# A change to a kernel

A Trainium2 kernel in raw Bass. Each change is traced through the code before it is run; then its result is given, and at the end why.

## The inputs

From the reference program:

~~~python
kernel_name = 'mk_xattn_ffn_d2_seqx_r4_30d0ad'
~~~

The reference program's inputs, by name, type and shape:

~~~text
x: float32 [4, 1024, 256]
ctx_768: float32 [4, 77, 192]
L0_xattn_Wq: float32 [256, 1024]
L0_xattn_Wk: float32 [192, 1024]
L0_xattn_Wv: float32 [192, 1024]
L0_xattn_Wo: float32 [1024, 256]
L0_xattn_bo: float32 [256]
L0_ffn_gate_w: float32 [8, 256]
L0_ffn_W1: float32 [8, 384, 256]
L0_ffn_W2: float32 [8, 256, 192]
L0_ffn_Ws1: float32 [768, 256]
L0_ffn_Ws2: float32 [256, 384]
L1_xattn_Wq: float32 [256, 256]
L1_xattn_bq: float32 [256]
L1_xattn_Wk: float32 [192, 256]
L1_xattn_bk: float32 [256]
L1_xattn_Wv: float32 [192, 256]
L1_xattn_bv: float32 [256]
L1_xattn_Wo: float32 [256, 256]
L1_xattn_bo: float32 [256]
L1_xattn_ln_gamma: float32 [256]
L1_xattn_ln_beta: float32 [256]
L1_ffn_weight: float32 [256, 256]
L1_ffn_bias: float32 [256]
~~~

## The kernel

This version passes the check below. Parts that the changes do not touch are left out, as marked.

~~~python
from contextlib import ExitStack
import concourse.bass as bass
from concourse import mybir
ALU = mybir.AluOpType
ACT = mybir.ActivationFunctionType
AX_X = mybir.AxisListType.X
F32 = mybir.dt.float32
F32R = mybir.dt.float32r
BF16 = mybir.dt.bfloat16
I32 = mybir.dt.int32
ds = bass.ds
P = 128
D = 256
DC = D // P
B, N = 4, 1024
T = B * N
TB = 512
TJ = TB // P
NBLK = T // TB
# ... lines 20 to 28 left out
def f32(ap):
    return ap.bitcast(F32)
# ... lines 31 to 46 left out
def ffn_scales(dve, limit, scale_row, amax, done):
# ... lines 48 to 51 left out
    dve.reciprocal(limit[:, 0:1], limit[:, 0:1]).then_inc(done, 1)
# ... lines 53 to 55 left out
    dve.reciprocal(limit[:, 1:2], limit[:, 0:1]).then_inc(done, 1)
# ... lines 57 to 69 left out
HK = H0 * KEYS
# ... lines 71 to 85 left out
def attention0_weights(nc, g, w, xd, ctx):
    sb = lambda name, shape, dt: ctx.enter_context(nc.sbuf_tensor(name, shape, dt))
# ... lines 88 to 98 left out
    with ExitStack() as tmp:
        t = lambda name, shape, dt: tmp.enter_context(nc.sbuf_tensor(name, shape, dt))
        sem = lambda name: tmp.enter_context(nc.semaphore(name))
# ... lines 102 to 111 left out
        bank = [tmp.enter_context(nc.psum_tensor(f"w0_bank{i}", [P, 512], F32)) for i in range(8)]
# ... lines 113 to 116 left out
        ident_zero, ident_done, bd_zero, consts = sem("ident_zero"), sem("ident_done"), sem("bd_zero"), sem("consts")
# ... lines 118 to 129 left out
        with nc.Block() as block:
            @block.sync
            def _(sp):
# ... lines 133 to 136 left out
                sp.dma_start(g["x"][:, 0, :, :], w["x"][0, 0:TB, :].rearrange("(p j) d -> p j d", j=TJ)).then_inc(x0_in, 16)
# ... lines 138 to 140 left out
                sp.dma_start(g["x"][:, 1, :, :], w["x"][0, TB:N, :].rearrange("(p j) d -> p j d", j=TJ)).then_inc(x_in, 16)
# ... lines 142 to 148 left out
            def _(gp):
# ... lines 150 to 154 left out
                gp.memset(g["minus_half"][:, :], -0.5).then_inc(consts, 1)
                gp.memset(g["half"][:, :], 0.5)
                gp.memset(g["eps"][:, :], LN_EPS).then_inc(consts, 1)
# ... lines 158 to 161 left out
                gp.wait_ge(consts, 2)
# ... lines 163 to 165 left out
            def _(act):
                for c in range(CC):
                    act.wait_ge(ctx_mm, c + 1)
                    act.activation(ctxT[0][:, c, :], bank_of(c)[0:CP, 0:CK], ACT.Copy).then_inc(ctx_hi, 1)
                act.wait_ge(wk_in, 16)
                act.activation(wk[0][:, :, :], wks[:, :, :], ACT.Copy).then_inc(w_hi, 1)
                act.wait_ge(fqT_mm, 1)
                act.activation(g["ffn_wqT"][:, :, :], turned[:, :].rearrange("p (c o) -> p c o", c=DC), ACT.Copy).then_inc(fqT_out, 1)
                act.wait_ge(wv_in, 16)
                act.activation(wv[0][:, :, :], wvs[:, :, :], ACT.Copy).then_inc(w_hi, 1)
                for p in range(PAIRS):
                    act.wait_ge(k_mm, p + 1)
                    act.activation(g["kT"][:, p, :], bank_of(K_USE + p)[:, 0:CK], ACT.Copy).then_inc(k_out, 1)
                act.wait_ge(k_out, PAIRS)
                act.wait_ge(bd_zero, 1)
                for half in range(2):
                    dst, src = keys_diagonal(0, half)
                    act.activation(dst, src, ACT.Copy).then_inc(kbd_hi, 1)
                for a in range(PAIRS // 2):
                    act.wait_ge(wq_mm, a + 1)
                    act.activation(g["wqT"][0][:, 2 * a:2 * (a + 1), :], bank_of(Q_USE + a)[:, :].rearrange("p (a d) -> p a d", a=2),
                                   ACT.Copy, scale=DH0 ** -0.5).then_inc(wq_hi, 1)
                act.wait_ge(wo_in, 16)
                act.activation(g["wo"][0][:, :, :], wos[:, :, :], ACT.Copy).then_inc(wo_hi, 1)
                for p in range(PAIRS):
                    act.wait_ge(v_mm, p + 1)
                    act.activation(g["vT"][:, p, :], bank_of(V_USE + p)[:, 0:CK], ACT.Copy).then_inc(v_out, 1)
                    if p in (4, 5):
                        dc = p - 4
                        act.wait_ge(xT_mm, dc + 1)
                        act.activation(g["xnT0"][0][:, dc, :], bank_of(X_USE + dc)[:, :], ACT.Copy).then_inc(xT_hi, 1)
            @block.vector
            def _(dve):
# ... lines 199 to 213 left out
                dve.tensor_tensor(fq[:, :, :], fq[:, :, :], fe[:, :, :], ALU.subtract).then_inc(fq_step, 1)
                for c in range(CC):
                    dve.wait_ge(ctx_hi, c + 1)
                    dve.tensor_tensor(ctxT[1][:, c, :], bank_of(c)[0:CP, 0:CK], f32(ctxT[0][:, c, :]),
                                      ALU.subtract).then_inc(ctx_lo, 1)
                for n, (dst, src) in enumerate(((wk, wks), (wv, wvs))):
                    dve.wait_ge(w_hi, n + 1)
                    dve.tensor_tensor(dst[1][:, :, :], src[:, :, :], f32(dst[0][:, :, :]), ALU.subtract).then_inc(w_lo, 1)
# ... lines 222 to 232 left out
                for a in range(PAIRS // 2):
                    dve.wait_ge(wq_hi, a + 1)
                    pair2 = slice(2 * a, 2 * (a + 1))
                    dve.scalar_tensor_tensor(g["wqT"][1][:, pair2, :], bank_of(Q_USE + a)[:, :].rearrange("p (a d) -> p a d", a=2),
                                             DH0 ** -0.5, f32(g["wqT"][0][:, pair2, :]), ALU.mult, ALU.subtract).then_inc(wq_lo, 1)
# ... lines 238 to 322 left out
def attention0(nc, g):
    with ExitStack() as ctx:
        sb = lambda name, shape, dt: ctx.enter_context(nc.sbuf_tensor(name, shape, dt))
        sem = lambda name: ctx.enter_context(nc.semaphore(name))
# ... lines 327 to 330 left out
        prob = [sb(f"prob{s}", [P, HK], F32) for s in range(2)]
# ... lines 332 to 335 left out
        tr = [ctx.enter_context(nc.psum_tensor(f"tr0_{s}", [P, 512], F32)) for s in range(2)]
# ... lines 337 to 373 left out
        with nc.Block() as block:
# ... lines 375 to 412 left out
            def _(act):
                def diagonals(b, kind):
                    for half in range(2):
                        r, *dst = diagonal(0, half)
                        act.activation(dst[kind], (g["kT"], g["vT"])[kind][r, :, ds(b * KEYS, KEYS)], ACT.Copy).then_inc(bd_hi, 1)
                def split_x(b, blk, dc):
                    act.wait_ge(tr_mm, transpose_use0(b, "x", blk, dc) + 1)
                    act.activation(xnT[blk][0][:, dc, :], tr_of("x", blk, dc)[:, :], ACT.Copy).then_inc(tr_hi, 1)
                def split_p(b, t, gr):
# ... lines 422 to 425 left out
                    act.activation(probT[t % 2][0][:, c0:c0 + n, :], tr_of("p", t, gr)[:, 0:n * P].rearrange("p (c q) -> p c q", q=P),
                                   ACT.Copy).then_inc(tr_hi, 1)
                def exps(b, t, k):
# ... lines 429 to 433 left out
                    for n, h in enumerate(range(BANK_HEAD0[k], BANK_HEAD0[k] + BANK_HEADS[k])):
                        last = act.activation(prob[t % 2][:, h * KEYS:(h + 1) * KEYS],
# ... lines 436 to 438 left out
                def split_m(b, n):
                    act.wait_ge(prep_mm, b * PREP_USES + n + 1)
                    dc, p0, np = M_GROUPS[n]
                    act.activation(m[0][:, dc, p0 * PAIR_COLS:(p0 + np) * PAIR_COLS], prep_bank[n][:, 0:np * PAIR_COLS],
                                   ACT.Copy).then_inc(prep_hi, 1)
                def split_u(b, q):
                    n, c = M_USES + q, 2 * q
                    act.wait_ge(prep_mm, b * PREP_USES + n + 1)
                    act.activation(u[0][:, c:c + 2, :], prep_bank[n][:, :].rearrange("p (c d) -> p c d", d=D),
                                   ACT.Copy).then_inc(prep_hi, 1)
# ... lines 449 to 491 left out
            def _(dve):
                def diagonals(b, kind):
                    for half in range(2):
                        r, *hi = diagonal(0, half)
                        r, *lo = diagonal(1, half)
                        dve.wait_ge(bd_hi, b * 4 + kind * 2 + half - 1)
                        dve.tensor_tensor(lo[kind], (g["kT"], g["vT"])[kind][r, :, ds(b * KEYS, KEYS)], f32(hi[kind]),
                                          ALU.subtract).then_inc(bd_lo, 1)
                def stats_of(b, blk):
                    layer_norm_stats(dve, x_tile(b, blk), stats, mean_var, mv_ready)
                def norm_of(b, blk):
                    dve.wait_ge(rstd_ready, b * BPB + blk)
                    for j in range(TJ):
                        last = dve.tensor_scalar(xn[:, j, :], x_tile(b, blk)(j), mean_var[:, j, 0:1], rstd[:, j:j + 1],
                                                 ALU.subtract, ALU.mult)
                    last.then_inc(xn_ready, 1)
                def split_x(b, blk, dc):
                    dve.wait_ge(tr_hi, transpose_use0(b, "x", blk, dc) + 1)
                    dve.tensor_tensor(xnT[blk][1][:, dc, :], tr_of("x", blk, dc)[:, :], f32(xnT[blk][0][:, dc, :]), ALU.subtract).then_inc(tr_lo, 1)
                def split_p(b, t, gr):
                    c0, n = TR_GROUPS[gr]
                    dve.wait_ge(tr_hi, transpose_use0(b, "p", t, gr) + 1)
                    dve.tensor_tensor(probT[t % 2][1][:, c0:c0 + n, :], tr_of("p", t, gr)[:, 0:n * P].rearrange("p (c q) -> p c q", q=P),
                                      f32(probT[t % 2][0][:, c0:c0 + n, :]), ALU.subtract).then_inc(tr_lo, 1)
# ... lines 516 to 518 left out
                def sums(b, t, k):
# ... lines 520 to 522 left out
                    dve.reciprocal(row_inv[t % 2][:, heads(k)], row_sum[:, heads(k)]).then_inc(inv_ready, 1)
                def split_m(b, n):
                    dve.wait_ge(prep_hi, b * PREP_USES + n + 1)
                    dc, p0, np = M_GROUPS[n]
                    c = slice(p0 * PAIR_COLS, (p0 + np) * PAIR_COLS)
                    dve.tensor_tensor(m[1][:, dc, c], prep_bank[n][:, 0:np * PAIR_COLS], f32(m[0][:, dc, c]),
                                      ALU.subtract).then_inc(prep_lo, 1)
                def split_u(b, q):
                    n, c = M_USES + q, 2 * q
                    dve.wait_ge(prep_hi, b * PREP_USES + n + 1)
                    dve.tensor_tensor(u[1][:, c:c + 2, :], prep_bank[n][:, :].rearrange("p (c d) -> p c d", d=D),
                                      f32(u[0][:, c:c + 2, :]), ALU.subtract).then_inc(prep_lo, 1)
# ... lines 535 to 605 left out
            def _(pe):
# ... lines 607 to 617 left out
                def transpose_p(b, t, gr):
# ... lines 619 to 621 left out
                    for c in range(c0, c0 + nch):
                        w = min(P, HK - c * P)
                        last = pe.transpose(tr_of("p", t, gr)[0:w, (c - c0) * P:(c - c0 + 1) * P], prob[t % 2][:, c * P:c * P + w], g["ident"][:, :])
# ... lines 625 to 667 left out
                def outputs(b, t, chunks=range(KCH)):
# ... lines 669 to 674 left out
                    for c in chunks:
                        rows = min(P, HK - c * P)
                        for q, (i, k) in enumerate(HI_LO_PASSES):
                            last = pe.matmul(acc[t % 2][:, 0:D], probT[t % 2][i][0:rows, c, :], u[k][0:rows, c, :],
# ... lines 679 to 731 left out
HALF = HH * KEYS
C3 = -(-HALF // P)
NORM_EPS = 1e-12
NC3 = DC * C3
# ... lines 736 to 738 left out
A_ROWS, A_SUMS = HA * DH3, HA
B_ROWS, B_SUMS = DC * HB * DH3, DC * HB
# ... lines 741 to 744 left out
SUM_ROWS = [A_ROWS] * DC + [B_ROWS]
SUM_COLS = [A_SUMS] * DC + [B_SUMS]
SUM_AT = [32 * i for i in range(DC + 1)]
SUM_END = SUM_AT[-1] + SUM_COLS[-1]
SPREAD_AT = 0
HEAD_ROWS_AT = SPREAD_AT + C3 * P
SUM_SPREAD_AT = HEAD_ROWS_AT + HALF
ROW_HEAD_AT = SUM_SPREAD_AT + sum(SUM_ROWS)
OSUM_AT = ROW_HEAD_AT + C3 * HH
CONST_COLS = OSUM_AT + TB
def attention1_constants(g):
    consts = g["consts"]
# ... lines 757 to 762 stand in the diff
E, H2 = 8, 192
NS = 2
TOP_K = 2
# ... lines 766 to 776 left out
def experts(nc, g, w, xd):
    with ExitStack() as ctx:
        sb = lambda name, shape, dt: ctx.enter_context(nc.sbuf_tensor(name, shape, dt))
        pb = lambda name: ctx.enter_context(nc.psum_tensor(name, [P, 512], F32))
# ... lines 781 to 786 left out
        stage = [g["consts"][:, i * 4 * D:(i + 1) * 4 * D] for i in range(STAGES)]
        xn = [sb(f"xn1_{s}", [P, TJ, D], F32) for s in range(XN_BUFS)]
        xnT = [[sb(f"xnT1_{s}_{i}", [P, DC, TB], F32R) for i in range(2)] for s in range(2)]
# ... lines 790 to 793 left out
        before, rank = sb("before", [P, E, E], F32), sb("rank", [P, TJ, E], F32)
# ... lines 795 to 811 left out
        gated = [sb(f"gated{s}", [P, TB], F32) for s in range(2)]
        hid = [sb(f"hid{s}", [P, TB], F32) for s in range(3)]
        hidT = [[sb(f"hidT{s}_{i}", [P, TB], F32R) for i in range(2)] for s in range(3)]
        py, pg = [pb(f"py{s}") for s in range(2)], [pb(f"pg{s}") for s in range(2)]
# ... lines 816 to 828 left out
        LAST = NBLK - 1
# ... lines 830 to 837 left out
        def piece(n, i):
            kind, *at = PIECES[n]
            if kind == "ws1":
                return ws1[i][:, at[0], :, :, :].rearrange("p s c h -> p (s c h)")
            if kind == "ws2":
                return ws2[i][:, :, :].rearrange("p c d -> p (c d)")
            if kind == "w1":
                return w1[i][:, at[0], at[1]:at[1] + 2, :].rearrange("p e h -> p (e h)")
            return (w2a if kind == "w2a" else w2b)[i][:, at[0]:at[0] + 4, :].rearrange("p e d -> p (e d)")
# ... lines 847 to 850 left out
        def stage_count(n):
            return 16 * sum(stage_loads(k) for k in range(n % STAGES, n + 1, STAGES))
# ... lines 853 to 896 left out
        def pe_up(pe, n, c):
            if SHARED * n + c >= 2:
                pe.wait_ge(s["hid_done"], SHARED * n + c - 1)
            bank = up_bank(n, c)
            for yg, out in ((0, py), (1, pg)):
                for q, (i, k) in enumerate(HI_LO_PASSES):
                    for dc in range(DC):
                        last = pe.matmul(out[bank][:, :], ws1[i][:, dc, yg, c, :], xnT[n % 2][k][:, dc, :],
# ... lines 905 to 944 left out
        def pe_tile_down(pe, i, expert):
# ... lines 946 to 949 left out
            one = lambda tile, rows: tile[rows, ds(expert, 1), :].rearrange("p a d -> p (a d)")
            whole = slice(0, P)
# ... lines 952 to 964 left out
        def act_split_x(act, n, dc):
# ... lines 966 to 968 left out
            act.activation(xnT[n % 2][0][:, dc, :], turned(n, dc)[:, :], ACT.Copy).then_inc(s["tr_hi"], 1)
        def act_silu(act, n, c):
            bank = up_bank(n, c)
# ... lines 972 to 974 left out
            act.activation(gated[bank][:, :], pg[bank][:, :], ACT.Silu).then_inc(s["silu_done"], 1)
        def act_weights(act, n):
            act.wait_ge(stage_in[n % STAGES], stage_count(n))
            act.activation(piece(n, 0), staged(n), ACT.Copy).then_inc(s["w_hi"], 1)
        def act_hidden(act, n, c):
# ... lines 980 to 982 left out
            act.activation(hidT[c][0][:, :], hid[c][:, :], ACT.Copy).then_inc(s["hid_hi"], 1)
        def act_block(act, n):
            for c in range(SHARED):
# ... lines 986 to 995 left out
                if c < 2 and FIRST_ROUTED + 2 * n + c < len(PIECES):
                    act_weights(act, FIRST_ROUTED + 2 * n + c)
                if c == 0 and n + 2 <= LAST:
                    act_normalize(act, n + 2)
        def act_tile_split(act, i):
            act.wait_ge(s["xT_mm"], i + 1)
            act.activation(xtT[i % 2][0], xT_bank[i % 2][:, 0:D].rearrange("p (c q) -> p c q", q=P), ACT.Copy).then_inc(s["xT_hi"], 1)
# ... lines 1003 to 1005 left out
        def act_tile_hidden(act, i):
            act.wait_ge(s["hT_mm"], i + 1)
            act.activation(hTa[i % 2][0], pg[i % 2][:, 0:P], ACT.Copy)
            act.activation(hTb[i % 2][0:REST, :], pg[i % 2][0:REST, P:2 * P], ACT.Copy).then_inc(s["hT_hi"], 1)
# ... lines 1010 to 1014 left out
        def dve_split_x(dve, n, dc):
            dve.wait_ge(s["tr_hi"], DC * n + dc + 1)
            dve.tensor_tensor(xnT[n % 2][1][:, dc, :], turned(n, dc)[:, :], f32(xnT[n % 2][0][:, dc, :]), ALU.subtract).then_inc(s["tr_lo"], 1)
# ... lines 1018 to 1052 left out
        def dve_hidden(dve, n, c):
            bank = up_bank(n, c)
# ... lines 1055 to 1057 left out
            dve.tensor_tensor(hid[c][:, :], py[bank][:, :], gated[bank][:, :], ALU.mult).then_inc(s["hid_done"], 1)
        def dve_weights(dve, n):
            dve.wait_ge(s["w_hi"], n + 1)
            dve.tensor_tensor(piece(n, 1), staged(n), f32(piece(n, 0)), ALU.subtract).then_inc(s["w_lo"], 1)
# ... lines 1062 to 1067 left out
        def dve_low(dve, n, c):
            dve.wait_ge(s["hid_hi"], SHARED * n + c + 1)
            dve.tensor_tensor(hidT[c][1][:, :], hid[c][:, :], f32(hidT[c][0][:, :]), ALU.subtract).then_inc(s["hid_lo"], 1)
# ... lines 1071 to 1098 left out
        def dve_list(dve):
            step = lambda k: dve.wait_ge(s["list_step"], k)
            dve.wait_ge(s["slot_step"], SLOT_STEPS * NBLK)
            dve.tensor_tensor(count[:, :], base[0:1, :], region0[:, :], ALU.subtract).then_inc(s["list_step"], 1)
# ... lines 1103 to 1128 left out
        def dve_tile_split(dve, i):
            dve.wait_ge(s["xT_hi"], i + 1)
            dve.tensor_tensor(xtT[i % 2][1], xT_bank[i % 2][:, 0:D].rearrange("p (c q) -> p c q", q=P), f32(xtT[i % 2][0]), ALU.subtract).then_inc(s["xT_lo"], 1)
# ... lines 1132 to 1134 left out
        def dve_tile_hidden(dve, i):
            dve.wait_ge(s["hT_hi"], i + 1)
            dve.tensor_tensor(hTa[i % 2][1], pg[i % 2][:, 0:P], f32(hTa[i % 2][0]), ALU.subtract)
            dve.tensor_tensor(hTb[i % 2][REST:P, :], pg[i % 2][0:REST, P:2 * P], f32(hTb[i % 2][0:REST, :]), ALU.subtract).then_inc(s["hT_lo"], 1)
# ... lines 1139 to 1143 left out
        def dve_route_shift(dve):
# ... lines 1145 to 1147 left out
            dve.tensor_tensor(logit[:, :, :, :], logit[:, :, :, :], gmax[:, :, :].unsqueeze(3).to_broadcast([P, NBLK, TJ, E]),
                              ALU.subtract).then_inc(s["shifted"], 1)
        def dve_route_weights(dve):
# ... lines 1151 to 1157 left out
            dve.reciprocal(gmax[:, :, :], gsum[:, :, :]).then_inc(s["weight_step"], 1)
# ... lines 1159 to 1175 left out
        def gp_constants(gp):
            gp.wait_ge(s["w_lo"], len(PIECES))
            ones_at = [g["spread"][:, 0:HALF], g["row_head"][:, :, :], g["head_rows"][:, :, :]] + [tile[:, :] for tile in g["spread_sum"]]
# ... lines 1179 to 1181 left out
            gp.memset(g["osum"][:, :], 1.0)
# ... lines 1183 to 1186 left out
            for tile, rows, at in zip(ones_at[3:], SUM_ROWS, SUM_AT):
                selections.append((tile, ((DH3 * at, -DH3, [[1, rows]]), (DH3 - 1 - DH3 * at, DH3, [[-1, rows]]))))
# ... lines 1189 to 1196 left out
        with nc.Block() as block:
            @block.sync
            def _(sp):
                def load_piece(n):
                    kind, *at = PIECES[n]
                    if n >= STAGES:
                        sp.wait_ge(s["w_lo"], n - STAGES + 1)
                    if kind == "ws1":
                        src = w["L0_ffn_Ws1"][at[0] * P:(at[0] + 1) * P, :]
                    elif kind == "ws2":
                        src = w["L0_ffn_Ws2"].rearrange("(c p) d -> p c d", p=P)
                    elif kind == "w1":
                        src = w["L0_ffn_W1"][at[0] * P:(at[0] + 1) * P, at[1]:at[1] + 2, :].rearrange("p e h -> p (e h)")
                    elif kind == "w2a":
                        src = w["L0_ffn_W2"][0:P, at[0]:at[0] + 4, :].rearrange("p e d -> p (e d)")
                    else:
                        src = w["L0_ffn_W2"][P:H2, at[0]:at[0] + 4, :].rearrange("p e d -> p (e d)")
# ... lines 1214 to 1275 left out
            def _(act):
                act.wait_ge(s["filled"], 3)
                act.activation(ones[:, :], ones_f[:, :], ACT.Copy).then_inc(s["const_ready"], 1)
                act.wait_ge(s["shaped"], 1)
                act.activation(earlier[:, :], earlier_f[:, :], ACT.Copy).then_inc(s["const_ready"], 1)
                act.wait_ge(s["gw_in"], 16)
                act.activation(gate[:, :, 0, :], gate_in[:, :, :], ACT.Copy).then_inc(s["gw_hi"], 1)
                act_normalize(act, 0)
                act_weights(act, 0)
                act_split_x(act, 0, 0)
                act_weights(act, 1)
                act_split_x(act, 0, 1)
                act_normalize(act, 1)
                act_weights(act, 2)
# ... lines 1290 to 1309 left out
            def _(dve):
# ... lines 1311 to 1314 left out
                dve.tensor_tensor(gate[:, :, 1, :], gate_in[:, :, :], f32(gate[:, :, 0, :]), ALU.subtract).then_inc(s["gw_lo"], 1)
# ... lines 1316 to 1390 left out
BIAS_AT = (0, 32, 64)
BIAS_END = BIAS_AT[-1] + 1
BIAS_STEPS = 3 * len(BIAS_AT)
def attention1(nc, g, w, xd, out):
    with ExitStack() as ctx:
        sb = lambda name, shape, dt: ctx.enter_context(nc.sbuf_tensor(name, shape, dt))
        pb = lambda name: ctx.enter_context(nc.psum_tensor(name, [P, 512], F32))
# ... lines 1398 to 1406 left out
        xnT = [sb(f"xnT3_{i}", [P, DC, TB], F32R) for i in range(2)]
# ... lines 1408 to 1411 left out
        qp, qres = [sb(f"qp{s}", [P, TJ, D], F32) for s in range(2)], [sb(f"qres{s}", [P, TJ, D], F32) for s in range(2)]
        qn = sb("qn", [P, TJ, D], F32)
        ssq, qinv = sb("ssq", [P, TJ], F32), sb("qinv", [P, TJ], F32)
# ... lines 1415 to 1421 stand in the diff
        score = [pb(f"score3_{s}") for s in range(2)]
        acc = [pb(f"acc3_{j}") for j in range(DC + 1)]
        tr, proj, wide = pb("tr3"), pb("proj3"), pb("wide3")
        names = ("mv_ready", "eps_done", "rstd_ready", "shift_ready", "xn_ready", "tr_mm", "tr_hi", "tr_lo", "proj_mm", "proj_out", "ssq_done", "root_done",
                 "qn_ready", "qres_ready", "kbd_ready", "score_mm", "exp_done", "pv_mm",
                 "sums_out", "acc_out", "oinv_ready", "wide_mm", "oT_ready", "y_mv", "y_eps", "y_rstd", "y_gamma", "beta_added",
# ... lines 1428 to 1433 left out
        ctxs = early(0, slice(0, B * CTX))[0:KEYS].rearrange("k (b c) -> k b c", c=CTX)
        wks, wvs = (early(1, slice(n * DC * D, (n + 1) * DC * D))[0:CP].rearrange("p (c d) -> p c d", d=D) for n in range(2))
        wqs = early(2, slice(0, DC * D)).rearrange("p (c d) -> p c d", d=D)
        bk, bv = early(2, slice(DC * D, DC * D + D)), early(2, slice(DC * D + D, DC * D + 2 * D))
        k_rows, k_squares, v_rows = (g["xf"][0:KEYS, 3 + n, :, :] for n in range(3))
        ctxT = [kbd[i][0:CP, :, :, :].rearrange("p f h k -> p (f h k)")[:, 0:CC * CK].rearrange("p (c k) -> p c k", k=CK) for i in range(2)]
        halves = lambda tile: [tile[0:CP, n, :].rearrange("p (c d) -> p c d", d=D) for n in range(2)]
        wk, wv = halves(qT[1][0]), halves(qT[1][1])
# ... lines 1442 to 1449 stand in the diff
        quarter = lambda m: flat(y)[0:1, m * D:(m + 1) * D]
        bias_part, scale_row = quarter(0), quarter(1).rearrange("o (i p) -> o i p", p=P)
        bias_piece = [flat(y)[0:1, 2 * D + m * P:2 * D + (m + 1) * P].bitcast(BF16) for m in range(len(BIAS_AT))]
        v = [routed[m // 2][:, m % 2, :, :].rearrange("p j d -> p (j d)") for m in range(V_BUFS)]
        e = [flat(tile) for tile in (qp[0], qp[1], qres[0])]
        half16 = lambda tile, m: flat(tile)[:, m * TB:(m + 1) * TB].bitcast(BF16)
# ... lines 1456 to 1458 left out
        ffn_acc, small = [score[0], score[1], acc[2], wide], tr
        ffn_names = ("bias_in", "small_mm", "limit_done", "v_ready", "e_ready", "m_ready", "t_done", "q_ready",
                     "tr_mm", "qT_out", "mm", "z_out", "x_out", "stored", "ident_out", "rows_set", "part_step")
        fs = {n: ctx.enter_context(nc.semaphore(n + "4")) for n in ffn_names}
# ... lines 1463 to 1466 left out
        banked = lambda bank: bank[:, :].rearrange("p (j d) -> p j d", d=D)
        LAST = NBLK - 1
# ... lines 1469 to 1477 left out
        def slot(n, c):
            return (NC3 * n + c) % PROB_BUFFERS
        def x_tile(n):
            return lambda j: g["x"][:, n, j, :]
        ACC_AT = {0: A_LAST, 1: C3 + A_LAST, 2: NC3 - 1}
# ... lines 1483 to 1524 left out
        def value_bank(m):
            return kv_bank[m % 4][:, 0:D] if m < C3 else wide[:, (m - C3) % 2 * D:((m - C3) % 2 + 1) * D]
# ... lines 1527 to 1553 left out
        def pe_outputs(pe, n, a):
# ... lines 1555 to 1562 left out
            for b in range(2):
                j = 2 * a + b
                for dc in range(DC):
                    last = pe.matmul(out_bank(n, a)[:, b * D:(b + 1) * D], oT[:, dc, j * P:(j + 1) * P], wo1[:, dc, :], start=(dc == 0), stop=(dc == DC - 1))
# ... lines 1567 to 1588 stand in the diff
                pe.wait_ge(s["kbd_ready"], DC * (n // BPB) + f + 1)
                pe.wait_ge(s["tr_lo"], tr_count(n, 1, f))
            if NC3 * n + c >= 2:
                pe.wait_ge(s["exp_done"], NC3 * n + c - 1)
            for q, (i, k) in enumerate(HI_LO_PASSES):
                keys = kbd[i][:, f, :, :].rearrange("p h k -> p (h k)")[:, cc * P:cc * P + rows]
                last = pe.matmul(score[c % 2][0:rows, :], keys, qT[n % 2][k][:, f, :], start=(q == 0), stop=(q == 2))
            last.then_inc(s["score_mm"], 1)
        def pe_values(pe, n, c):
            f, cc, rows = chunk(c)
            b = n // BPB
            pe.wait_ge(s["exp_done"], NC3 * n + c + 1)
            if c == 0 and n % BPB == 0:
                pe.wait_ge(s["vab_out"], C3 * (b + 1))
            p = prob[slot(n, c)][0:rows, :]
            if cc <= A_LAST:
                if cc == 0 and n:
                    pe.wait_ge(s["acc_out"], 3 * (n - 1) + f + 1)
                last = pe.matmul(acc[f][0:A_COLS, :], va[0:rows, b, f, cc, :], p, start=(cc == 0), stop=(cc == A_LAST))
            if cc >= B_FIRST:
                if f == 0 and cc == B_FIRST and n:
                    pe.wait_ge(s["acc_out"], 3 * n)
                last = pe.matmul(acc[DC][0:B_COLS, :], vb[0:rows, b, f, cc - B_FIRST, :], p, start=(f == 0 and cc == B_FIRST),
                                 stop=(c == NC3 - 1))
            last.then_inc(s["pv_mm"], 1)
# ... lines 1614 to 1624 left out
        def pe_block(pe, n):
            for c in range(NC3):
                if c + 2 < NC3:
                    pe_scores(pe, n, c + 2)
                elif n < LAST:
                    pe_scores(pe, n + 1, c + 2 - NC3)
# ... lines 1631 to 1642 left out
                if n + 1 < LAST and c in (7, 8):
                    pe_transpose_x(pe, n + 2, c - 7)
        def act_weights(act, n):
# ... lines 1646 to 1651 stand in the diff
        def act_keys(act, f):
            act.wait_ge(s["kT_mm"], f + 1)
            act.activation(k1T[0][:, f, :], score[f][:, 0:CK], ACT.Copy).then_inc(s["kT_hi"], 1)
        def act_split(act, n, kind, dc, dst):
            act.wait_ge(s["tr_mm"], tr_count(n, kind, dc))
            act.activation(dst[0][:, dc, :], turned(n, kind, dc)[:, :], ACT.Copy).then_inc(s["tr_hi"], 1)
# ... lines 1658 to 1662 left out
        def act_unit_queries(act, n):
            act.wait_ge(s["root_done"], 2 * (n + 1))
            for j in range(TJ):
                last = act.activation(qn[:, j, :], qp[n % 2][:, j, :], ACT.Copy, scale=qinv[:, j:j + 1])
# ... lines 1667 to 1675 left out
        def act_exp(act, n, c):
            rows = chunk(c)[2]
            act.wait_ge(s["score_mm"], NC3 * n + c + 1)
            if NC3 * n + c >= PROB_BUFFERS:
                act.wait_ge(s["pv_mm"], NC3 * n + c - PROB_BUFFERS + 1)
            act.activation(prob[slot(n, c)][0:rows, :], score[c % 2][0:rows, :], ACT.Exp, scale=DH3 ** -0.5).then_inc(s["exp_done"], 1)
        def act_raw(act, n, i):
            rows, sums = SUM_ROWS[i], SUM_COLS[i]
            act.wait_ge(s["pv_mm"], NC3 * n + ACC_AT[i] + 1)
            if n:
                act.wait_ge(s["oT_ready"], 3 * (n - 1) + i + 1)
            act.activation(g["osum"][SUM_AT[i]:SUM_AT[i] + sums, :], acc[i][rows:rows + sums, :], ACT.Copy).then_inc(s["sums_out"], 1)
            act.activation(oraw[i][0:rows, :], acc[i][0:rows, :], ACT.Copy).then_inc(s["acc_out"], 1)
# ... lines 1689 to 1694 left out
        def act_first_block(act):
            for c in range(NC3):
                act_exp(act, *((0, c + 1) if c + 1 < NC3 else (1, 0)))
# ... lines 1698 to 1714 left out
        def act_block(act, n):
            for c in range(NC3):
                if n > 0 and c == 0:
                    act_raw(act, n - 1, 2)
                if c + 1 < NC3:
# ... lines 1720 to 1739 left out
        def dve_weights(dve, n):
            dst, src = ((wk, wks), (wv, wvs), (wq1, wqs))[n]
            dve.wait_ge(s["w_hi"], n + 1)
            dve.tensor_tensor(dst[1][:, :, :], src[:, :, :], f32(dst[0][:, :, :]), ALU.subtract).then_inc(s["w_lo"], 1)
        def dve_context(dve, c):
            dve.wait_ge(s["ctx_hi"], c + 1)
            dve.tensor_tensor(ctxT[1][:, c, :], score[c][0:CP, 0:CK], f32(ctxT[0][:, c, :]), ALU.subtract).then_inc(s["ctx_lo"], 1)
# ... lines 1747 to 1759 left out
        def dve_unit_keys(dve):
# ... lines 1761 to 1763 left out
            dve.reciprocal(kinv[:, :], knorm[:, :]).then_inc(s["inv_out"], 1)
            dve.wait_ge(s["inv_out"], 1)
            dve.tensor_tensor(k_rows[:, :, :], k_rows[:, :, :], kinv[:, :].unsqueeze(2).to_broadcast([KEYS, B, D]), ALU.mult).then_inc(s["kn_out"], 1)
        def dve_keys(dve, f):
            dve.wait_ge(s["kT_hi"], f + 1)
            dve.tensor_tensor(k1T[1][:, f, :], score[f][:, 0:CK], f32(k1T[0][:, f, :]), ALU.subtract).then_inc(s["kT_lo"], 1)
# ... lines 1770 to 1790 left out
        def dve_split(dve, n, kind, dc, dst):
            dve.wait_ge(s["tr_hi"], tr_count(n, kind, dc))
            dve.tensor_tensor(dst[1][:, dc, :], turned(n, kind, dc)[:, :], f32(dst[0][:, dc, :]), ALU.subtract).then_inc(s["tr_lo"], 1)
# ... lines 1794 to 1814 left out
            if n == 0:
                dve.wait_ge(s["row_in"], 16 * 3)
            dve.wait_ge(s["proj_out"], proj_count(n, 0, 1))
            dve.tensor_tensor(qres[n % 2][:, :, :], qp[n % 2][:, :, :], four_tiles(bo1), ALU.add).then_inc(s["qres_ready"], 1)
# ... lines 1819 to 1831 stand in the diff
            if a == 0 and i == 0:
                dve.wait_ge(s["proj_mm"], proj_count(LAST - 1, 1, 1))
            if i < DC:
                last = dve.tensor_tensor(oT[0:A_ROWS, i, tokens(a)], last_spread(i, a)[0:A_ROWS, tokens(a)], oraw[i][0:A_ROWS, tokens(a)], ALU.mult)
            else:
                for fh in range(DC):
                    r = slice(fh * HB * DH3, (fh + 1) * HB * DH3)
                    last = dve.tensor_tensor(oT[A_ROWS:P, fh, tokens(a)], last_spread(i, a)[r, tokens(a)], oraw[i][r, tokens(a)], ALU.mult)
            last.then_inc(s["oT_ready"], 1)
        def dve_divide(dve, n, i):
            dve.wait_ge(s["wide_mm"], 3 * n + i + 1)
# ... lines 1843 to 1845 left out
            if i < DC:
                last = dve.tensor_tensor(oT[0:A_ROWS, i, :], wide[0:A_ROWS, :], oraw[i][0:A_ROWS, :], ALU.mult)
            else:
                for f in range(DC):
                    r = slice(f * HB * DH3, (f + 1) * HB * DH3)
                    last = dve.tensor_tensor(oT[A_ROWS:P, f, :], wide[r, :], oraw[i][r, :], ALU.mult)
# ... lines 1852 to 1865 left out
        def dve_gamma(dve, n, a):
            dve.wait_ge(s["y_mv"], 2 * n + a + 1)
            for j in (2 * a, 2 * a + 1):
                last = dve.scalar_tensor_tensor(y[:, j, :], y[:, j, :], y_mean_var[:, j, 0:1], gamma[:, :], ALU.subtract, ALU.mult)
# ... lines 1870 to 1892 left out
        def dve_last_shift_half(dve, a):
            js = slice(2 * a, 2 * a + 2)
# ... lines 1895 to 1981 left out
        def gp_gather(gp, n, first=0, last=TOP_K * TJ):
# ... lines 1983 to 2000 left out
        def gp_y_half(gp, a):
            js = slice(2 * a, 2 * a + 2)
# ... lines 2003 to 2006 left out
        def gp_last_rstd_half(gp, a):
            js = slice(2 * a, 2 * a + 2)
# ... lines 2009 to 2026 left out
        def gp_block(gp, n):
            nxt, nxt2, nxt3, prv, prv2 = n < LAST, n + 1 < LAST, n + 3 <= LAST, n > 0, n > 1
            turn = nxt and n % BPB == BPB - 1
            if n % BPB == 0 and n:
                gp.wait_ge(s["x_done"], n - 1)
                gp.wait_ge(s["score_mm"], NC3 * n)
# ... lines 2033 to 2035 left out
            if turn:
                gp.wait_ge(s["score_mm"], NC3 * n + C3)
# ... lines 2038 to 2050 left out
        with nc.Block() as block:
            @block.sync
            def _(sp):
# ... lines 2054 to 2056 left out
                sp.dma_start(bk, w["L1_xattn_bk"].partition_broadcast(P)).then_inc(s["bk_in"], 16)
                sp.dma_start(wqs[:, :, :], w["L1_xattn_Wq"].rearrange("(c p) n -> p c n", p=P)).then_inc(s["wq_in"], 16)
                sp.dma_start(bv, w["L1_xattn_bv"].partition_broadcast(P)).then_inc(s["bv_in"], 16)
                sp.dma_start(bq1[:, :], w["L1_xattn_bq"].partition_broadcast(P)).then_inc(s["bq_in"], 16)
# ... lines 2061 to 2066 stand in the diff
                    sp.wait_ge(fs["x_out"], n + 1)
                    sp.dma_start(out_blocks[:, n, :, :], g["x"][:, n, :, :]).then_inc(fs["stored"], 16)
                sp.wait_ge(fs["stored"], 16 * NBLK)
            @block.gpsimd
            def _(gp):
# ... lines 2072 to 2078 left out
                gp_keys(gp, 0, 0)
                gp_root(gp, 0)
                gp_keys(gp, 0, 1)
                gp_gather(gp, 2, 0, 2)
# ... lines 2083 to 2089 stand in the diff
                gp_y_half(gp, 0)
                gp_last_rstd_half(gp, 0)
# ... lines 2092 to 2097 stand in the diff
                gp.tensor_scalar(bias_part, ffn_bias[:, :], scales[0:1, 0:1], g["ffn_w_scales"][0:1, 0:1], ALU.mult, ALU.mult).then_inc(fs["part_step"], 1)
                for n, at in enumerate(BIAS_AT):
                    step(3 * n + 1)
                    gp.tensor_copy(bias_piece[n], bias_part).then_inc(fs["part_step"], 1)
                    step(3 * n + 2)
                    gp.tensor_copy(bias_rows[at:at + 1, :], bias_piece[n]).then_inc(fs["part_step"], 1)
                    if n + 1 < len(BIAS_AT):
                        gp.tensor_tensor(bias_part, bias_part, bias_piece[n], ALU.subtract).then_inc(fs["part_step"], 1)
            @block.scalar
# ... lines 2107 to 2114 stand in the diff
                    act_split(act, 0, 0, dc, xnT)
                for f in range(DC):
                    act_keys(act, f)
                for a in range(2):
# ... lines 2119 to 2132 left out
                act.activation(ident16[:, :], g["ident"][:, :], ACT.Copy).then_inc(fs["ident_out"], 1)
                def scaled(n):
                    if n >= V_BUFS:
                        act.wait_ge(fs["q_ready"], n - V_BUFS + 1)
                    act.activation(v[n % V_BUFS], g["xf"][:, n, :, :].rearrange("p j d -> p (j d)"), ACT.Copy, scale=scales[:, 0:1]).then_inc(fs["v_ready"], 1)
# ... lines 2138 to 2140 left out
                def copy_qT(n):
# ... lines 2142 to 2144 left out
                    act.activation(q16T[n % 2], tr16[n % 2], ACT.Copy).then_inc(fs["qT_out"], 1)
                def finish(n):
                    if n >= 2:
                        act.wait_ge(fs["x_out"], n - 1)
                    for a in range(2):
                        act.wait_ge(fs["mm"], 2 * n + a + 1)
                        act.activation(z[n % 2][:, 2 * a * D:2 * (a + 1) * D], ffn_acc[2 * (n % 2) + a][:, :], ACT.Copy,
# ... lines 2152 to 2170 left out
            def _(dve):
# ... lines 2172 to 2243 left out
                def rounded(n):
# ... lines 2245 to 2249 left out
                    dve.scalar_tensor_tensor(q16[n % 2], e[n % E_BUFS], ROUND_AT * FP8_MIN_NORMAL, v[n % V_BUFS],
                                             ALU.add, ALU.subtract).then_inc(fs["q_ready"], 1)
# ... lines 2252 to 2265 left out
            def _(pe):
# ... lines 2267 to 2295 left out
                def transposes(n):
# ... lines 2297 to 2299 left out
                    for j in range(TJ):
                        for dc in range(DC):
                            last = pe.transpose(tr16[n % 2][:, j, dc, :], q16[n % 2][:, j * D + dc * P:j * D + (dc + 1) * P], ident16[:, :])
                    last.then_inc(fs["tr_mm"], 1)
                def products(n):
# ... lines 2305 to 2307 left out
                    for a in range(2):
                        for b in range(2):
                            j = 2 * a + b
                            bank = ffn_acc[2 * (n % 2) + a][:, b * D:(b + 1) * D]
                            for dc in range(DC):
                                pe.matmul(bank, q16T[n % 2][:, j, dc, :], g["ffn_wqT"][:, dc, :], start=(dc == 0), stop=False)
                            if n == 0 and j == 0:
                                pe.wait_ge(fs["part_step"], BIAS_STEPS)
                                pe.wait_ge(fs["rows_set"], 2)
                            last = pe.matmul(bank, minus_one[:, :], bias_rows[:, :], start=False, stop=True)
# ... lines 2318 to 2323 left out
def program(nc, w, out):
    with ExitStack() as ctx:
        g = {}
        sb = lambda name, shape, dt: ctx.enter_context(nc.sbuf_tensor(name, shape, dt))
# ... lines 2328 to 2340 left out
        g["consts"] = sb("consts", [P, CONST_COLS], F32)
# ... lines 2342 to 2366 left out
~~~

## The check

Each version is built for the chip and then run in the instruction-level simulator with its race detector on. The run must end, and the outputs must be finite and agree with the reference within bounds. A version can fail by a data race, a semaphore race, a deadlock, NaN or inf, wrong values, a read of memory that it has not written, or a refusal by the build. The simulator fills memory that was never written with NaN and refuses most reads of bytes that still belong to an earlier tile.

## Change 1, to the kernel above

~~~diff
--- before.py
+++ after.py
@@ -757,6 +757,7 @@
     g["spread"] = consts[0:KEYS, SPREAD_AT:SPREAD_AT + C3 * P]
     g["head_rows"] = consts[:, HEAD_ROWS_AT:HEAD_ROWS_AT + HALF].rearrange("p (h k) -> p h k", k=KEYS)
     at = [SUM_SPREAD_AT + sum(SUM_ROWS[:i]) for i in range(DC + 1)]
+    g["sum_spread"] = consts[:, SUM_SPREAD_AT:SUM_SPREAD_AT + sum(SUM_ROWS)]
     g["spread_sum"] = [consts[:, a:a + rows] for a, rows in zip(at, SUM_ROWS)]
     g["row_head"] = consts[:, ROW_HEAD_AT:ROW_HEAD_AT + C3 * HH].rearrange("p (c h) -> p c h", h=HH)
     g["osum"] = consts[:, OSUM_AT:OSUM_AT + TB]
@@ -1415,7 +1416,9 @@
         qT = [[sb(f"qT{s}_{i}", [P, DC, TB], F32R) for i in range(2)] for s in range(2)]
         prob = [sb(f"prob3_{s}", [P, TB], F32) for s in range(PROB_BUFFERS)]
         oraw = [sb(f"oraw{i}", [P, TB], F32) for i in range(DC + 1)]
-        oinv = sb("oinv", [P, TB], F32)
+        oinv_hi, oinv_lo = (sb(f"oinv_{n}", [P, TB], F32R) for n in ("hi", "lo"))
+        spread_sums = sb("spread_sums", [P, sum(SUM_ROWS)], F32R)
+        sum_spread = [spread_sums[:, sum(SUM_ROWS[:i]):sum(SUM_ROWS[:i + 1])] for i in range(DC + 1)]
         oT = sb("oT", [P, DC, TB], F32)
         y = sb("y3", [P, TJ, D], F32)
         routed = [sb(f"routed{i}", [P, TOP_K, TJ, D], F32) for i in range(2)]
@@ -1442,8 +1445,8 @@
         row_head = g["row_head"]
         kv_bank = [acc[0], acc[1], acc[2], wide]
         SPREAD = [(b, c) for b in range(B) for c in range(C3)]
-        bias_rows, minus_one = sb("ffn_bias_rows", [BIAS_END, D], BF16), sb("ffn_minus_one", [BIAS_END, P], BF16)
-        ffn_bias, ident16 = sb("ffn_bias", [1, D], F32), sb("ffn_ident", [P, P], BF16)
+        ident16, ffn_bias = prob[0][:, 0:P // 2].bitcast(BF16), prob[2][0:1, 0:D]
+        minus_one, bias_rows = prob[1][0:BIAS_END, 0:P // 2].bitcast(BF16), prob[1][0:BIAS_END, P:P + D // 2].bitcast(BF16)
         amax, limit = sb("x_amax", [P, 1], F32), sb("x_limit", [1, 2], F32)
         scales, dequant, floor = sb("scales", [P, 2], F32), sb("dequant", [P, 1], F32), sb("floor", [P, 1], F32)
         flat = lambda tile: tile[:, :, :].rearrange("p j d -> p (j d)")
@@ -1567,22 +1570,25 @@
             last.then_inc(s["proj_mm"], 1)
         def pe_spread(pe, n, i):
             at, rows = slice(SUM_AT[i], SUM_AT[i] + SUM_COLS[i]), SUM_ROWS[i]
-            pe.wait_ge(s["oinv_ready"], n + 1)
+            pe.wait_ge(s["oinv_ready"], 3 * (n + 1))
             if 3 * n + i:
                 pe.wait_ge(s["oT_ready"], 3 * n + i)
-            pe.matmul(wide[0:rows, :], g["spread_sum"][i][at, :], oinv[at, :], start=True, stop=True).then_inc(s["wide_mm"], 1)
+            pe.matmul(wide[0:rows, :], sum_spread[i][at, :], oinv_hi[at, :], start=True, stop=False)
+            pe.matmul(wide[0:rows, :], sum_spread[i][at, :], oinv_lo[at, :], start=False, stop=True).then_inc(s["wide_mm"], 1)
         def last_spread(i, a):
             return ((wide, score[0], score[1]), (acc[0], acc[1], acc[2]))[a][i]
         def tokens(a):
             return slice(2 * a * P, 2 * (a + 1) * P)
         def pe_spread_last(pe, i, a):
             at, rows = slice(SUM_AT[i], SUM_AT[i] + SUM_COLS[i]), SUM_ROWS[i]
-            pe.wait_ge(s["oinv_ready"], LAST + 1 + a)
+            pe.wait_ge(s["oinv_ready"], 3 * (LAST + 1 + a))
             if a == 0 and i == 0:
                 pe.wait_ge(s["oT_ready"], 3 * LAST)
             if a == 1:
                 pe.wait_ge(s["acc_out"], 3 * LAST + i + 1)
-            pe.matmul(last_spread(i, a)[0:rows, tokens(a)], g["spread_sum"][i][at, :], oinv[at, tokens(a)], start=True, stop=True).then_inc(s["wide_mm"], 1)
+            bank = last_spread(i, a)[0:rows, tokens(a)]
+            pe.matmul(bank, sum_spread[i][at, :], oinv_hi[at, tokens(a)], start=True, stop=False)
+            pe.matmul(bank, sum_spread[i][at, :], oinv_lo[at, tokens(a)], start=False, stop=True).then_inc(s["wide_mm"], 1)
         def pe_scores(pe, n, c):
             f, cc, rows = chunk(c)
             if cc == 0:
@@ -1646,6 +1652,8 @@
             dst, src, ready = ((wk, wks, "wk_in"), (wv, wvs, "wv_in"), (wq1, wqs, "wq_in"))[n]
             act.wait_ge(s[ready], 16)
             act.activation(dst[0][:, :, :], src[:, :, :], ACT.Copy).then_inc(s["w_hi"], 1)
+        def act_sum_spread(act):
+            act.activation(spread_sums[:, :], g["sum_spread"], ACT.Copy)
         def act_context(act, c):
             act.wait_ge(s["ctx_mm"], c + 1)
             act.activation(ctxT[0][:, c, :], score[c][0:CP, 0:CK], ACT.Copy).then_inc(s["ctx_hi"], 1)
@@ -1819,13 +1827,20 @@
         def dve_beta(dve, n):
             dve.wait_ge(s["xn_ready"], n + 1)
             dve.tensor_tensor(g["x"][:, n, :, :], g["x"][:, n, :, :], four_tiles(beta), ALU.add).then_inc(s["beta_added"], 1)
+        def dve_split_inverse(dve, m, at):
+            dve.wait_ge(s["oinv_ready"], 3 * m + 1)
+            dve.tensor_copy(oinv_hi[0:SUM_END, at], g["osum"][0:SUM_END, at]).then_inc(s["oinv_ready"], 1)
+            dve.wait_ge(s["oinv_ready"], 3 * m + 2)
+            dve.tensor_tensor(oinv_lo[0:SUM_END, at], g["osum"][0:SUM_END, at], f32(oinv_hi[0:SUM_END, at]), ALU.subtract).then_inc(s["oinv_ready"], 1)
         def dve_inverse_sums(dve, n):
             dve.wait_ge(s["sums_out"], 3 * (n + 1))
-            dve.reciprocal(oinv[0:SUM_END, :], g["osum"][0:SUM_END, :]).then_inc(s["oinv_ready"], 1)
+            dve.reciprocal(g["osum"][0:SUM_END, :], g["osum"][0:SUM_END, :]).then_inc(s["oinv_ready"], 1)
+            dve_split_inverse(dve, n, slice(0, TB))
         def dve_inverse_sums_last(dve, a):
             if a == 0:
                 dve.wait_ge(s["sums_out"], 3 * (LAST + 1))
-            dve.reciprocal(oinv[0:SUM_END, tokens(a)], g["osum"][0:SUM_END, tokens(a)]).then_inc(s["oinv_ready"], 1)
+            dve.reciprocal(g["osum"][0:SUM_END, tokens(a)], g["osum"][0:SUM_END, tokens(a)]).then_inc(s["oinv_ready"], 1)
+            dve_split_inverse(dve, LAST + a, tokens(a))
         def dve_divide_last(dve, i, a):
             dve.wait_ge(s["wide_mm"], 3 * LAST + 3 * a + i + 1)
             dve.wait_ge(s["acc_out"], 3 * LAST + i + 1)
@@ -2061,6 +2076,7 @@
                 sp.dma_start(wo1[:, :, :], w["L1_xattn_Wo"].rearrange("(c p) n -> p c n", p=P)).then_inc(s["wo_in"], 16)
                 for dst, src in ((bo1, w["L1_xattn_bo"]), (gamma, w["L1_xattn_ln_gamma"]), (beta, w["L1_xattn_ln_beta"])):
                     sp.dma_start(dst[:, :], src.partition_broadcast(P)).then_inc(s["row_in"], 16)
+                sp.wait_ge(s["pv_mm"], NC3 * (NBLK))
                 sp.dma_start(ffn_bias[:, :], w["L1_ffn_bias"].unsqueeze(0)).then_inc(fs["bias_in"], 16)
                 out_blocks = out.rearrange("b (n p j) d -> p (b n) j d", p=P, j=TJ)
                 for n in range(NBLK):
@@ -2083,7 +2099,6 @@
                 gp_ln(gp, 1)
                 gp_gather(gp, 2, 2)
                 gp.memset(bias_rows[:, :], 0.0).then_inc(fs["rows_set"], 1)
-                gp.memset(minus_one[:, :], -1.0).then_inc(fs["rows_set"], 1)
                 for n in range(NBLK):
                     gp_block(gp, n)
                 gp_last_rstd(gp, LAST - 1)
@@ -2092,6 +2107,9 @@
                 gp_y_half(gp, 1)
                 gp_last_rstd_half(gp, 1)
                 step = lambda n: gp.wait_ge(fs["part_step"], n)
+                gp.wait_ge(s["pv_mm"], NC3 * (NBLK))
+                gp.memset(bias_rows[:, :], 0.0).then_inc(fs["rows_set"], 1)
+                gp.memset(minus_one[:, :], -1.0).then_inc(fs["rows_set"], 1)
                 gp.wait_ge(fs["bias_in"], 16)
                 gp.wait_ge(fs["rows_set"], 2)
                 gp.wait_ge(fs["limit_done"], 7)
@@ -2107,8 +2125,10 @@
             def _(act):
                 for c in range(CC):
                     act_context(act, c)
-                for n in range(3):
+                for n in range(2):
                     act_weights(act, n)
+                act_sum_spread(act)
+                act_weights(act, 2)
                 for a in range(2):
                     act_normalize(act, 0, a)
                 for dc in range(DC):
~~~

### Trace

1. The hunks in order.
 - `g["sum_spread"]` is a new view over the columns that the three `spread_sum` views share.
 - `oinv` becomes `oinv_hi` and `oinv_lo` in F32R; `spread_sums` and its slices `sum_spread[i]` are new.
 - `ident16`, `ffn_bias`, `minus_one` and `bias_rows` lose their own tensors and become views of `prob[0]`, `prob[2]`, `prob[1]` and `prob[1]`.
 - `pe_spread` and `pe_spread_last` become two matmuls each, with `oinv_ready` counts tripled.
 - `act_sum_spread` is new.
 - `dve_split_inverse` is new; the reciprocals work in place on `g["osum"]`.
 - SP waits for `pv_mm` before the `ffn_bias` load.
 - GpSimd: the early `minus_one` memset goes, the early `bias_rows` memset stays as context; after the last `gp_last_rstd_half`, a `pv_mm` wait and both memsets are added.
 - ACT: `act_sum_spread` is called between weights 1 and 2.

2. Shapes of the new views. `prob[1][0:BIAS_END, 0:P // 2].bitcast(BF16)` is 64 fp32 words, so 128 bf16, equal to the old `[BIAS_END, P]`. `P:P + D // 2` is columns 128 to 255, 128 words, so 256 bf16, equal to `[BIAS_END, D]`; BIAS_END is 65. `ident16` is 128 bf16 wide. `prob[2][0:1, 0:D]` is 256 fp32. The two views in `prob[1]` are disjoint (columns 0 to 63 and 128 to 255). Start offsets suit the dtypes.

3. Space per partition: `oinv` 2048 bytes goes and hi plus lo bring 4096; the four removed tensors free 512 + 256 + 1024 + 256 = 2048. `spread_sums` adds 4 × sum(SUM_ROWS) bytes: A_ROWS plus HB × DH3 fills 128 partitions of `oT`, so the sum is 256 and the cost 1024 bytes. The total cannot be formed from the printed lines.

4. `oinv_ready` counts. Each `dve_inverse_sums(n)` now gives three: reciprocal to 3n+1, `tensor_copy` to 3n+2, subtract to 3n+3. `dve_split_inverse(m)` waits 3m+1, then 3m+2. n=0: 1, 2, 3, and PE waits 3. n=1: 4, 5, 6, and PE waits 6. For the last block, a=0 uses m=LAST and PE waits 3(LAST+1); a=1 uses m=LAST+1 and PE waits 3(LAST+2). All match, and every read after write on DVE has a wait, which the Trainium skill's VectorE page demands even within one engine.

5. Does the in-place `osum` get overwritten by ACT too soon? `act_raw(n, i)` waits `oT_ready` at 3(n-1)+i+1; `oT_ready` comes from a divide that waited for `wide_mm`, whose matmul waited for all three `oinv_ready` counts of that block. The DVE reads of `osum` precede that. Gap partitions hold 1.0 from `gp.memset(g["osum"][:, :], 1.0)`, and the reciprocal keeps 1.0. Hi and lo are rewritten only after the earlier block's divides, which follow the matmuls that read them. This suspicion is answered by the `oT_ready` wait.

6. PSUM group: first matmul `start=True, stop=False`, second `start=False, stop=True`, same bank, same rows; hi plus lo adds up. The sum is finished at the second, which carries `wide_mm`. For the last block, a different token half of a bank gets its own start, but each half `a` sits in different banks by `last_spread`. Fine.

7. `act_sum_spread` has no increment. Its reader is the first `pe_spread`, which waits for `oinv_ready`; DVE reached that after `sums_out`, incremented by a later ACT instruction. ACT is strict FIFO by the skill, and the chain runs through later work there. The source is written by `gp_constants` in the earlier stage's Block.

8. Late views. SP waits `pv_mm` ≥ NC3·NBLK before loading into `prob[2]`, and GpSimd waits the same before its memsets: all value matmuls, hence all reads of `prob`, are done, and each followed its exp. The wait before the ACT write of `ident16` is in left-out lines; `act_raw` for the last block, i=2, waits `pv_mm` at NC3·LAST+NC3, the same total, if it precedes.

9. The early memset is the remaining one: `gp.memset(bias_rows[:, :], 0.0).then_inc(fs["rows_set"], 1)` still stands before `for n in range(NBLK): gp_block(gp, n)`, under the name that now means `prob[1][0:65, 128:256]`. Is it ordered against the first use of `prob[1]` as a probability buffer? `slot(0, 1)` is 1 modulo PROB_BUFFERS, so `act_exp(act, 0, 1)` writes `prob[1][0:rows, :]`, all 512 columns, over those bytes.

10. What that exp waits for: `score_mm` ≥ 2. Its PE producer waits `kbd_ready` and `tr_lo`. For chunks of f=0 the count is `kbd_ready` ≥ 1, which follows `gp_keys(gp, 0, 0)`; f=1 asks for 2, from `gp_keys(gp, 0, 1)`. Both calls come before the memset in GpSimd's stream, as do `gp_root(gp, 0)` and `gp_ln(gp, 1)`. So nothing printed that the exp waits for is issued at or after the memset.

11. The other way round: does the memset wait for `prob[1]` to be free? Only gathers and `gp_ln(gp, 1)` stand directly before it; no `pv_mm` or `exp_done` wait is printed there, and its own increment, `rows_set`, is waited on only near the end (`gp.wait_ge(fs["rows_set"], 2)` and PE's FFN wait). Neither side therefore waits on the other. The exp on ACT and the value matmul `va ... p` on PE both touch bytes that GpSimd writes with nothing between. If the memset lands after the exp, zeros replace 128 query columns for up to 65 keys. Some bodies of `gp_gather` and `gp_ln` are left out, but no wait in them could order the memset before the exp, and one on the first `pv_mm` would have no purpose there in the older version.

12. The same leftover makes `rows_set` reach 3 instead of 2. The wait for 2 is then met by the early memset plus the late `bias_rows` memset, without `minus_one`. PE reads `minus_one` after `rows_set` ≥ 2 and `part_step` ≥ 9; the latter follows the `minus_one` memset only by GpSimd order. This is a miscount of the same origin.

13. Forecast: the kernel would build and run into an unordered pair on `prob[1]` in the first block: the GpSimd memset of the aliased `bias_rows` against ACT's exp for chunk 1 and its PE reader. The missing order holds on every schedule, so the race detector should report it before any value comparison matters.

Verdict before the run: it fails with a data race (chance of passing: 4 in 100).

### Result

The version failed with a data race.

~~~text
RaceCondition: Single-core race (core 0)
WRITE(prob3_1) without proper synchronization with prior op WRITE(prob3_1) which is Pool instruction #286, but this WRITE is only synchronized with Pool instructions through #279.
Prior Instruction I-12344 :  PL Memset out=[dt.bfloat16@prob3_1_set+256:[[1024, 65], [1, 256]]] mode=Const constant=0  update:S[rows_set4]++1
Current Instruction I-12702 : ACT Activation wait:S[score_mm3]>=2 out=[dt.float32@prob3_1_set:[[512, 128], [1, 512]]] in=[dt.float32@score3_1_set:[[512, 128], [1, 512]], 0, 0.25, 0] func=ActivationFunctionType.Exp  update:S[exp_done3]++1
~~~

## Trying a fix

Steps 9 to 11 found it: Pool #286, I-12344, is the leftover `bias_rows` memset on `prob3_1` at byte 256; ACT's I-12702 is chunk 1's exp, ordered through Pool #279 only. Deleting that memset suffices, and `rows_set` then ends at 2, mending step 12's count.

~~~diff
--- before.py
+++ after.py
@@ -2099,5 +2099,4 @@
                 gp_ln(gp, 1)
                 gp_gather(gp, 2, 2)
-                gp.memset(bias_rows[:, :], 0.0).then_inc(fs["rows_set"], 1)
                 for n in range(NBLK):
                     gp_block(gp, n)
~~~

Only the two memsets behind GpSimd's `pv_mm` wait remain, so every exp and value matmul on `prob[1]` precedes them, and `rows_set` reaches 2 only with both done. The remaining risk is the `ident16` write into `prob[0]`: its order after the last value matmul rests on left-out ACT lines, likely the last `act_raw`. The unsignalled `act_sum_spread` is covered by later ACT increments. A pass is likely. Chance of passing: 86 in 100.

The patched version passed the check.

The pass confirms that the deletion cures the fault: the later zeroing does the work, and no part of the change is given up. One figure is false: "at byte 256" should be bf16 element 256, which is byte 512, fp32 column 128. The forecast's `ident16` order was a guess at left-out lines; the detector reported no race there. Nothing was run on a chip, and the space total stays unproven beyond the build.

## Why change 1 failed

The rule is the message's: a write over bytes that another engine wrote needs an order after that earlier write. In the passing kernel `bias_rows` was a tensor of its own, `ffn_bias_rows`, so the early zeroing shared no bytes with a probability buffer and needed no order.

A chip can be harmed: the Trainium skill's overview calls unsynced access to one memory a real hazard, and a late memset would put zeros over probabilities that PE reads.

The trace in hindsight. The forecast was right, and by the reported cause; steps 9 to 11 decided it. The result settles the doubt over the left-out gather and norm bodies: the memset ran first, so no wait in them holds it behind the exp, and the message shows that nothing orders the exp after it. Recounted: 128 and 256 bf16 widths, 2048 bytes freed by the four small tensors against 2048 net for hi and lo, 256 columns of `spread_sums`, three `oinv_ready` counts per block and three per half of the last block, `rows_set` 3. Step 8 rests on left-out lines for the wait before the write of `ident16`; step 7 takes the call order of `act_raw` from partly printed code; the patched version passed with both unchanged. The miscount of `rows_set` in step 12, which no run reported as a fault, goes away in the patched version, where `rows_set` has two increments.

To carry over. When a tensor that had its own space becomes a view of a shared buffer, check that every remaining read and write under the old name, initializing memsets included, is ordered against the buffer's other uses and that no such use overwrites a value still to be read, and recount any semaphore whose increments were moved, added or dropped.
